# A change to a kernel

A Trainium2 kernel in Tile. Each change is traced through the code before it is run; then its result is given, and at the end why.

## The inputs

The reference program's inputs, by name, type and shape:

~~~text
L0_attn_x: float32 [8, 1024, 512]
L0_attn_W1: float32 [512, 3072]
L0_attn_b1: float32 [3072]
L0_attn_W2: float32 [1024, 512]
L0_attn_b2: float32 [512]
L0_attn_init_h: float32 [1024]
L0_ffn_gate_w: float32 [512, 32]
L0_ffn_shared_gate_w: float32 [512, 1024]
L0_ffn_shared_up_w: float32 [512, 1024]
L0_ffn_shared_down_w: float32 [1024, 512]
L0_ffn_routed_gate_w: float32 [32, 512, 1024]
L0_ffn_routed_up_w: float32 [32, 512, 1024]
L0_ffn_routed_down_w: float32 [32, 1024, 512]
~~~

## The kernel

This version passes the check below. Parts that the changes do not touch are left out, as marked.

~~~python
from contextlib import ExitStack
import concourse.bass as bass
import concourse.tile as tile
from concourse import mybir
from concourse.masks import make_identity
from concourse._compat import with_exitstack
FP = mybir.dt.float32
I32 = mybir.dt.int32
AF = mybir.ActivationFunctionType
ALU = mybir.AluOpType
AX = mybir.AxisListType
ET = mybir.EngineType
DRAM = bass.MemoryType.DRAM
PSUM = bass.MemoryType.PSUM
P = 128
T = 512
NT = T // P
BL = 32
NA = P // BL
C = 384
CT = C // P
WIDTHS = (
# ... lines 23 to 25 left out
EPS = 1e-5
# ... lines 27 to 44 left out
):
    nc = tc.nc
    B, S, H = x.shape
    N = B * S
    DI = init_h.shape[0]
    E, _, I = rgate_w.shape
    KH = H // P
    NJ = DI // P
    NI = I // P
    NTILE = N // P
    NCHUNK = N // T
    CPS = S // T
    assert len(WIDTHS) == E and max(WIDTHS) <= C and list(WIDTHS) == sorted(WIDTHS, reverse=True)
    KOV = -(-(N - WIDTHS[-1]) // C)
    least = [sum(w + 1 for w in WIDTHS[E - m :]) for m in range(1, E + 1)]
    MAXOV = max(m + 1 + (N - n) // C for m, n in enumerate(least) if n <= N)
    NCOL = (E + MAXOV) * CT
    HA = H // NA
    xf = x.rearrange("b s h -> (b s) h")
    of = out.rearrange("b s h -> (b s) h")
    const = ctx.enter_context(tc.tile_pool(name="const", bufs=1))
    dram = ctx.enter_context(tc.tile_pool(name="dram", bufs=1, space=DRAM))
    xnd = dram.tile([N, H], FP, name="xnd")
    rec1 = dram.tile([N + 1, H], FP, name="rec1")
    rec2 = dram.tile([N + 1, 3 * H], FP, name="rec2")
    def work(name):
        return pools["work"].tile([P, 512], FP, tag="w", name=name)
    pools = {}
    ident = const.tile([P, P], FP, name="ident")
    make_identity(nc, ident)
    ones = const.tile([P, P], FP, name="ones")
    nc.vector.memset(ones, 1.0)
    upper = const.tile([P, P], FP, name="upper")
# ... lines 78 to 82 left out
    def iota(name, n, step, base, cm=0):
        tf = const.tile([P, n], FP, name=name)
        def fill():
            ti = const.tile([P, n], I32, name=name + "_i", tag="iota_i")
            nc.gpsimd.iota(ti, pattern=[[step, n]], base=base, channel_multiplier=cm)
            nc.vector.tensor_copy(tf, ti)
        later.append(fill)
        return tf
    NIO = max(NCOL, P)
# ... lines 92 to 95 left out
    wid = const.tile([P, E], FP, name="wid")
    def widths(first, last):
        for e in range(first, last):
            nc.vector.memset(wid[:, e : e + 1], float(WIDTHS[e]))
    tok = iota("tok", NTILE, P, 0, cm=1)
    mhalf = const.tile([P, NT], FP, name="mhalf")
    nc.vector.memset(mhalf, -0.5)
    gw = const.tile([P, KH, E], FP, name="gw")
    b2b = const.tile([P, H], FP, name="b2b")
    piece = const.tile([P, 1], FP, name="piece")
    carry = const.tile([P, NJ], FP, name="carry")
    rank = const.tile([P, NTILE], FP, name="rank")
    emax = const.tile([P, NTILE], FP, name="emax")
    ovexp = const.tile([P, MAXOV], I32, name="ovexp")
    nov = const.tile([P, 1], I32, name="nov")
    eid = const.tile([P, E], I32, name="eid")
    def expert(where):
        e = nc.values_load(
            where, engines=[ET.SP], min_val=0, max_val=E - 1,
            skip_runtime_bounds_check_because="the numbers of experts, or a count of them, clamped",
        )
        return [w[bass.ds(e, 1)].rearrange("o a b -> (o a) b") for w in (rgate_w, rup_w, rdown_w)]
    class Chunk:
        def __init__(self, alloc, alloc_w, name, cols, fours, width, w_src, whole=False, direct=True):
            self.whole = whole
            self.direct = direct
            self.alloc, self.alloc_w, self.name, self.w_src = alloc, alloc_w, name, w_src
            self.width, self.cols, self.fours = width, cols, fours
            self.wt, self.src = [], None
            self.tiles = [
                (t, min(P, width - t * P)) for t in range(-(-width // P))
            ]
        def weight(self, tag):
            q = "gud".index(tag)
            w = self.alloc_w([P, KH * I], f"{self.name}_w{tag}")
            w = w.rearrange("p (k f) -> p k f", k=(KH, KH, NI)[q])
            self.src = self.src or self.w_src()
            rows = "(k p) f -> p k f" if tag == "d" else "(p k) f -> p k f"
            nc.sync.dma_start(out=w, in_=self.src[q].rearrange(rows, p=P))
            self.wt.append(w)
        def weights(self):
            for tag in "gud":
                self.weight(tag)
# ... lines 139 to 156 left out
        def gather_rest(self):
            self.rest = []
            for t, n in self.tiles:
                r = self.alloc([P, 3 * H], "rest", f"{self.name}_rest{t}")
                nc.gpsimd.indirect_dma_start(
                    out=r[:n, :], out_offset=None, in_=rec2[:, :],
                    in_offset=bass.IndirectOffsetOnAxis(ap=self.cols(t)[:n, :], axis=0),
                )
                self.rest.append(r)
# ... lines 166 to 191 left out
            def down(j, h):
                for m in range(KH):
                    nc.tensor.matmul(
                        accs[m][:, :W], lhsT=wd[:, j, m * P : (m + 1) * P], rhs=h[:, :W],
                        start=(j == 0), stop=(j == NI - 1),
                    )
# ... lines 198 to 205 left out
                            start=(k == 0), stop=(k == KH - 1),
                        )
                sig = alloc([P, C], "sig", f"{name}_sig{j}")
                nc.scalar.activation(sig[:, :W], g[:, :W], AF.Sigmoid)
                h = alloc([P, C], "h", f"{name}_h{j}")
                nc.vector.tensor_tensor(sig[:, :W], sig[:, :W], g[:, :W], ALU.mult)
                nc.vector.tensor_tensor(h[:, :W], sig[:, :W], u[:, :W], ALU.mult)
                if last is not None:
                    down(*last)
                last = (j, h)
                for step in between.get(j, ()):
                    step()
            down(*last)
            if self.direct:
                self.yT = alloc([P, KH, C], "yT", f"{name}_yT")
                for m in range(KH):
                    if m % 2:
                        nc.vector.tensor_copy(self.yT[:, m, :W], accs[m][:, :W])
                    else:
                        nc.scalar.copy(self.yT[:, m, :W], accs[m][:, :W])
                return
            nb = -(-W // BL)
            self.yT = alloc([P, C // BL, KH, BL], "yT", f"{name}_yT")
            for m in range(KH):
                nc.vector.transpose(
                    self.yT[:, :nb, m, :],
                    accs[m][:, : nb * BL].rearrange("p (b c) -> p b c", c=BL),
                )
        def store(self):
            nb = -(-self.width // BL)
            self.y = ydram[next(yturn) % len(ydram)]
            rows = self.y.rearrange("(b c) (a d) -> a c b d", c=BL, a=NA)
            for a in range(NA):
                nc.sync.dma_start(
                    out=rows[a, :, :nb, :],
                    in_=self.yT[a * BL : (a + 1) * BL, :nb].rearrange("p b m r -> p b (m r)"),
                )
        def fetch(self):
            rows, self.y = self.y, []
            for t, n in self.tiles:
                y = self.alloc([P, H], "y", f"{self.name}_y{t}")
                nc.sync.dma_start(out=y[:n, :], in_=rows[t * P : t * P + n, :])
                self.y.append(y)
        def sums(self, t):
            if t >= len(self.tiles):
                return
            n = self.tiles[t][1]
            name, alloc, r = self.name, self.alloc, self.rest[t]
            z = r[:n, 2 * H :]
            if self.direct:
                y = work(f"{name}_tb{t}")
                for m in range(KH):
                    nc.tensor.transpose(
                        y[:n, m * P : (m + 1) * P], self.yT[:, m, t * P : t * P + n], ident
                    )
                nc.vector.tensor_tensor(z, y[:n, :], z, ALU.add)
            else:
                zv = z.rearrange("p (m a r) -> p m a r", a=NA, r=BL)
                y = self.y[t][:n, :].rearrange("p (a m r) -> p m a r", a=NA, r=BL)
                nc.vector.tensor_tensor(zv, y, zv, ALU.add)
            sg = alloc([P, H], "s", f"{name}_s{t}")
            nc.scalar.activation(sg[:n, :], z, AF.Sigmoid)
            self.gate = getattr(self, "gate", {})
            self.gate[t] = z, sg
        def bias(self, t):
            if t < len(self.tiles):
                n, r = self.tiles[t][1], self.rest[t]
                nc.vector.tensor_tensor(r[:n, H : 2 * H], r[:n, H : 2 * H], b2b[:n, :], ALU.add)
        def finish(self, t):
            if t >= len(self.tiles):
                return
            n, col, r = self.tiles[t][1], self.cols(t), self.rest[t]
            z, sg = self.gate[t]
            nc.vector.tensor_tensor(z, z, sg[:n, :], ALU.mult)
            nc.vector.tensor_tensor(z, z, r[:n, H : 2 * H], ALU.mult)
            nc.vector.tensor_tensor(z, z, r[:n, :H], ALU.add)
            nc.gpsimd.indirect_dma_start(
                out=of[:, :], out_offset=bass.IndirectOffsetOnAxis(ap=col[:n, :], axis=0),
                in_=z, in_offset=None, bounds_check=N - 1, oob_is_err=False,
            )
    accs = []
    ydram = [dram.tile([C, H], FP, name=f"ydram{q}") for q in range(3)]
    yturn = iter(range(E))
    NW = 7
    turn = iter(range(3 * E))
    def alloc_w(shape, name):
        i = next(turn) % NW
        return pools["wa" if i < 4 else "wb"].tile(shape, FP, tag=f"w{i}", name=name)
    def alloc2(shape, tag, name):
        bufs = {"xs": 2 * CT, "xsT": 2, "sig": 2, "h": 3, "y": 3, "s": 2, "yT": 2, "rest": CT + 2}
        pool = pools["in" if tag in ("xs", "xsT") else "by"]
        return pool.tile(shape, FP, tag=tag, name=name, bufs=bufs[tag])
    chunks = [
        Chunk(
            alloc2, alloc_w, f"e{e}",
            lambda t, e=e: pools["idx"][:, e * CT + t : e * CT + t + 1],
            lambda t, b, e=e: pools["fours"][:, b, e * CT + t : e * CT + t + 1],
            WIDTHS[e], lambda e=e: expert(eid[0:1, e : e + 1]), e == 0, e == E - 1,
        )
        for e in range(E)
    ]
    NP = DI // (2 * P)
    JOBS = [
        (int(pair), kind)
        for word in "0fih 1fih 0gu 2fih 1gu 3fih 2gu 3gu".split()
        for pair, kinds in [(word[0], word[1:])] for kind in kinds
    ]
    JC = len(JOBS)
    SC = 7 * JC
    NJOB = NCHUNK * JC
    HT = T // 2
    KQ = KH // 2
    cols = {
        "f": (W1, DI), "i": (W1, 2 * DI), "h": (W1, 0), "g": (sgate_w, 0), "u": (sup_w, 0),
    }
    sdram = [dram.tile([P, 4 * KQ * P], FP, name=f"sdram{q}") for q in range(JC)]
    c1 = ExitStack()
    hp = c1.enter_context(tc.tile_pool(name="hp", bufs=1))
    xp = c1.enter_context(tc.tile_pool(name="xp", bufs=5))
    op = c1.enter_context(tc.tile_pool(name="op", bufs=1))
    sm = c1.enter_context(tc.tile_pool(name="sm", bufs=2))
    one = c1.enter_context(tc.tile_pool(name="one", bufs=1))
    ps_u = c1.enter_context(tc.tile_pool(name="ps_u", bufs=1, space=PSUM))
    pools["work"] = c1.enter_context(tc.tile_pool(name="ps_p", bufs=1, space=PSUM))
    order = ExitStack()
    order.enter_context(tc.manual_schedule())
    cj = ExitStack()
    jp = cj.enter_context(tc.tile_pool(name="jp", bufs=2, side="right"))
    ps_b = cj.enter_context(tc.tile_pool(name="ps_b", bufs=3, space=PSUM, side="right"))
    ps_x = cj.enter_context(tc.tile_pool(name="ps_x", bufs=1, space=PSUM, side="right"))
    now = 0
    steps = {}
    def at(slot, what, *args):
        assert slot >= now
        steps.setdefault(slot, []).append(lambda: what(*args))
    xnTs = {}
    class Prep:
        def __init__(self, c):
            self.c = c
            self.xs = {}
        def load(self, t):
            i = self.c * NT + t
            x_t = xp.tile([P, H], FP, tag="x", name=f"x{i}")
            nc.sync.dma_start(out=x_t, in_=xf[i * P : (i + 1) * P, :])
            self.xs[t] = x_t
        def stats(self, t):
            i = self.c * NT + t
            if t == 0:
                self.mv = sm.tile([P, NT, 2], FP, tag="mv", name=f"mv{self.c}")
                self.rs = sm.tile([P, NT], FP, tag="rs", name=f"rs{self.c}")
            st = sm.tile([P, 6], FP, tag="st", name=f"st{i}")
            nc.vector.bn_stats(st, self.xs[t])
            nc.vector.bn_aggr(self.mv[:, t, :], st)
        def variance(self, t, n):
            nc.vector.tensor_scalar(
                self.rs[:, t : t + n], self.mv[:, t : t + n, 1], EPS, None, ALU.add
            )
        def spread(self, t, n):
            rs = self.rs[:, t : t + n]
            nc.gpsimd.tensor_tensor(rs, rs, mhalf[:, :n], ALU.pow)
        def keep(self):
            rows = slice(self.c * T, (self.c + 1) * T)
            nc.sync.dma_start(out=rec2[rows, :H], in_=xf[rows, :])
        def normal(self, t):
            nc.vector.tensor_scalar(
                self.xs[t], self.xs[t], self.mv[:, t, 0:1], self.rs[:, t : t + 1],
                ALU.subtract, ALU.mult,
            )
        def store(self, t):
            i = (self.c * NT + t) * P
            nc.sync.dma_start(out=xnd[i : i + P, :], in_=self.xs[t])
        def pieces(self, t):
            i = (self.c * NT + t) * P
            x = self.xs[t] = xp.tile([P, NA, H // NA], FP, tag="x", name=f"xq{self.c * NT + t}")
            rows = xnd[i : i + P, :].rearrange("(b c) (a d) -> a c b d", c=BL, a=NA)
            for a in range(NA):
                nc.sync.dma_start(out=x[a * BL : (a + 1) * BL, :, :], in_=rows[a])
        def turn(self, t):
            if t == 0:
                xnTs[self.c] = jp.tile([P, KH, T], FP, tag="xnT", name=f"xnT{self.c}")
            nc.vector.transpose(
                xnTs[self.c][:, :, t * P : (t + 1) * P].rearrange("p k (b c) -> p b k c", c=BL),
                self.xs[t].rearrange("p b (r k) -> p b k r", k=KH),
            )
        def again(self, t):
            i = (self.c * NT + t) * P
            self.xs[t] = xp.tile([P, H], FP, tag="x", name=f"xr{self.c * NT + t}")
            nc.sync.dma_start(out=self.xs[t], in_=xnd[i : i + P, :])
        def transpose(self, t):
            if t == 0:
                xnTs[self.c] = jp.tile([P, KH, T], FP, tag="xnT", name=f"xnT{self.c}")
            if t > 1:
                tp = work(f"tp{self.c * NT + t}")
            else:
                tp = ps_x.tile([P, 512], FP, tag=f"x{t}", name=f"tp{t}")
            for k in range(KH):
                nc.tensor.transpose(
                    tp[:, k * P : (k + 1) * P], self.xs[t].rearrange("p (q k) -> p k q", k=KH)[:, k, :], ident
                )
            nc.scalar.copy(
                xnTs[self.c][:, :, t * P : (t + 1) * P],
                tp.rearrange("p (k q) -> p k q", k=KH),
            )
        def router(self):
            lgp = work(f"lgp{self.c}")
            for k in range(KH):
                nc.tensor.matmul(
                    lgp[k * E : (k + 1) * E, :], lhsT=gw[:, k, :], rhs=xnTs[self.c][:, k, :],
                    start=True, stop=True, tile_position=(0, k * E),
                )
            self.lgT = xp.tile([P, T], FP, tag="x", name=f"lgT{self.c}")
            nc.scalar.copy(self.lgT, lgp)
        def logits(self):
            self.ps = work(f"lgt{self.c}")
            for t in range(NT):
                nc.tensor.transpose(
                    self.ps[:, t * P : (t + 1) * P], self.lgT[:, t * P : (t + 1) * P], ident
                )
        def choose(self):
            c = self.c
            lg = self.lgT[:, : NT * E].rearrange("p (t e) -> p t e", t=NT)
            nc.vector.tensor_reduce(
                lg, self.ps.rearrange("p (t k e) -> p t e k", t=NT, k=KH), AX.X, ALU.add
            )
            self.top = top = sm.tile([P, NT], FP, tag="top", name=f"top{c}")
            nc.vector.tensor_reduce(top, lg, AX.X, ALU.max)
            oh = sm.tile([P, NT, E], FP, tag="oh", name=f"oh{c}")
            nc.vector.tensor_tensor(
                oh, lg, top.unsqueeze(2).to_broadcast([P, NT, E]), ALU.is_equal
            )
            nc.vector.tensor_tensor(
                oh, oh, desc.unsqueeze(1).to_broadcast([P, NT, E]), ALU.mult
            )
            nc.vector.tensor_reduce(emax[:, c * NT : (c + 1) * NT], oh, AX.X, ALU.max)
        def score(self):
            self.sc = sm.tile([P, NT], FP, tag="sc", name=f"sc{self.c}")
            nc.scalar.activation(self.sc, self.top, AF.Sigmoid)
        def scale(self, t):
            i = self.c * NT + t
            xn = self.xs.pop(t)
            nc.vector.tensor_scalar(xn, xn, self.sc[:, t : t + 1], None, ALU.mult)
            at(now + 2, lambda: nc.sync.dma_start(out=rec1[i * P : (i + 1) * P, :], in_=xn))
        def plan(self, g):
            g += 50 if self.c == 1 else 0
            for t in range(NT):
                at(g + 2 + 2 * t, self.load, t)
                at(g + 16 + 2 * t, self.stats, t)
                at(g + 32 + 2 * t, self.normal, t)
                at(g + 35 + 2 * t, self.store, t)
                at(g + 43 + 2 * t, self.pieces, t)
                at(g + 50 + 2 * t, self.turn, t)
                at(g + 72 + 2 * t, self.again, t)
                at(g + 86 + t, self.scale, t)
            at(g + 12, self.keep)
            at(g + 24, self.variance, 0, NT)
            at(g + 28, self.spread, 0, NT)
            at(g + 66, self.router)
            at(g + 72, self.logits)
            at(g + 76, self.choose)
            at(g + 80, self.score)
    first = Prep(0)
    for t in range(NT):
        first.load(t)
    vrow = const.tile([4 * NJ, P], FP, name="vrow")
    nc.sync.dma_start(out=vrow[0 : 3 * NJ, :], in_=b1.rearrange("(c p) -> c p", p=P))
    nc.sync.dma_start(out=vrow[3 * NJ :, :], in_=init_h.rearrange("(c p) -> c p", p=P))
    natural = {}
    def load(n):
        p, kind = JOBS[n % JC]
        src, base = cols[kind]
        base += p * 2 * P
        w = natural[n] = jp.tile([P, KH, 2 * P], FP, tag="nat", name=f"nat{n}", bufs=4)
        nc.sync.dma_start(
            out=w, in_=src[:, base : base + 2 * P].rearrange("(p k) f -> p k f", p=P)
        )
    for n in range(3):
        load(n)
    nc.sync.dma_start(out=gw, in_=gate_w.rearrange("(p k) e -> p k e", p=P))
    def zero_rows():
        for a in range(NA):
            nc.vector.memset(piece[a * BL : (a + 1) * BL, :], float(a))
        nc.sync.dma_start(out=b2b, in_=b2.unsqueeze(0).to_broadcast([P, H]))
        zrow = op.tile([1, H], FP, tag="ea", name="zrow")
        nc.vector.memset(zrow, 0.0)
        nc.gpsimd.dma_start(out=rec1[N : N + 1, :], in_=zrow)
        for q in range(3):
            nc.gpsimd.dma_start(out=rec2[N : N + 1, q * H : (q + 1) * H], in_=zrow)
    at(30, zero_rows)
    at(4, later[0])
    for k, fill in enumerate(later[1:]):
        at(36 + 4 * k, fill)
    for k in range(4):
        at(60 + 3 * k, widths, k * E // 4, (k + 1) * E // 4)
    def blocks(n):
        w = natural[n]
        return [w[:, k : k + KQ, m : m + P] for m in (0, P) for k in (0, KQ)]
    sums = {}
    def sum_tile(n):
        sums[n] = jp.tile([P, 4, KQ, P], FP, tag="sums", name=f"sums{n}", bufs=3)
    def combine(n, q):
        if q == 0:
            sum_tile(n)
        s = sums[n]
        A11, A12, A21, A22 = blocks(n)
        if q == 0:
            nc.gpsimd.tensor_tensor(s[:, 0], A21, A22, ALU.add)
        elif q == 1:
            nc.vector.tensor_tensor(s[:, 1], s[:, 0], A11, ALU.subtract)
        elif q == 3:
            nc.gpsimd.tensor_tensor(s[:, 3], A12, s[:, 1], ALU.subtract)
        else:
            nc.vector.tensor_tensor(s[:, 2], A11, A21, ALU.subtract)
    def save(n):
        nc.sync.dma_start(
            out=sdram[n % JC][:, :], in_=sums[n].rearrange("p s k f -> p (s k f)")
        )
    def fetch(n):
        sum_tile(n)
        nc.sync.dma_start(
            out=sums[n].rearrange("p s k f -> p (s k f)"), in_=sdram[n % JC][:, :]
        )
    for n in range(NJOB):
        if n >= 3:
            at(7 * (n - 2) + 2, load, n)
        if n >= JC:
            at(7 * (n - 2) + 4, fetch, n)
        else:
            for q, s in ((0, 0), (2, 2), (1, 4), (3, 7)):
                at(7 * n + s, combine, n, q)
            at(7 * n + 10, save, n)
    tsum = {}
    def t_sum(c, q):
        b = xnTs[c]
        B11, B12, B21, B22 = (
            b[:, k : k + KQ, m : m + HT] for k in (0, KQ) for m in (0, HT)
        )
        o = jp.tile([P, KQ, HT], FP, tag=f"t{q}", name=f"t{q}_{c}", bufs=1)
        l, r = {
            1: lambda: (B12, B11), 2: lambda: (B22, tsum[c, 1]),
            3: lambda: (B22, B12), 4: lambda: (B21, tsum[c, 2]),
        }[q]()
        nc.vector.tensor_tensor(o, l, r, ALU.subtract)
        tsum[c, q] = o
    for c in range(1, NCHUNK):
        for q, s in ((1, -5), (2, -2), (3, 3), (4, 8)):
            at(SC * c + s, t_sum, c, q)
    outs, banks = {}, {}
    def out_of(n):
        c, q = divmod(n, JC)
        p, kind = JOBS[q]
        outs[n] = jp.tile([P, 2, T], FP, tag="out", name=f"{kind}{c}_{p}", bufs=7)
        return outs[n]
    def bias(n, block):
        p, kind = JOBS[n % JC]
        col = "hfi".index(kind) * NJ + 2 * p + block
        return vec[:, col : col + 1]
    def plain(n, s):
        kind = JOBS[n % JC][1]
        for m in (s, s + 1) if s == 6 else (s,):
            block, k = divmod(m, KH)
            if k == 0 and n:
                banks[n, block] = ps_b.tile([P, 512], FP, tag="b", name=f"b{block}_{n}")
            ps = banks[n, block]
            part = slice(0 if n else HT, T)
            nc.tensor.matmul(
                ps[:, part], lhsT=natural[n][:, k, block * P : (block + 1) * P],
                rhs=xnTs[0][:, k, part], start=(k == 0), stop=(k == KH - 1),
            )
            if k == KH - 1:
                o = outs[n] if block else out_of(n)
                if kind in "gu":
                    nc.scalar.copy(o[:, block, :], ps)
                else:
                    nc.scalar.activation(o[:, block, :], ps, AF.Identity, bias=bias(n, block))
    def first_half():
        for block in range(2):
            ps = banks[0, block] = ps_b.tile([P, 512], FP, tag="b", name=f"b{block}_0")
            for k in range(KH):
                nc.tensor.matmul(
                    ps[:, :HT], lhsT=natural[0][:, k, block * P : (block + 1) * P],
                    rhs=xnTs[0][:, k, :HT], start=(k == 0), stop=(k == KH - 1),
                )
    def multiply(name, n):
        c = n // JC
        kind = JOBS[n % JC][1]
        A11, A12, A21, A22 = blocks(n)
        S = sums.get(n)
        b = xnTs[c]
        def B(k, m):
            return b[:, k * KQ : (k + 1) * KQ, m * HT : (m + 1) * HT]
        lhs, rhs, bank = {
            "P1": lambda: (A11, B(0, 0), "b"),
            "P2": lambda: (A12, B(1, 0), "a"),
            "P3": lambda: (S[:, 3], B(1, 1), "c"),
            "P4": lambda: (A22, tsum[c, 4], "b"),
            "P5": lambda: (S[:, 0], tsum[c, 1], "c"),
            "P6": lambda: (S[:, 1], tsum[c, 2], "b"),
            "P7": lambda: (S[:, 2], tsum[c, 3], "b"),
        }[name]()
        new = name in ("P1", "P2", "P5")
        if new:
            if bank == "b":
                ps = ps_b.tile([P, 512], FP, tag="b", name=f"b{n}")
            else:
                ps = ps_x.tile([P, 512], FP, tag=f"x{(n + (bank == 'a')) % 2}", name=f"{bank}{n}")
            banks[n, bank] = ps
        ps = banks[n, bank][:, :HT]
        for k in range(KQ):
            nc.tensor.matmul(
                ps, lhsT=lhs[:, k, :], rhs=rhs[:, k, :],
                start=(new and k == 0), stop=(k == KQ - 1),
                skip_group_check=True,
            )
        def part(tag, bufs):
            o = jp.tile([P, HT], FP, tag=tag, name=f"{tag}{n}", bufs=bufs)
            outs[n, tag] = o
            return o
        def evict(o, block):
            if block is None or kind in "gu":
                nc.scalar.copy(o, ps)
            else:
                nc.scalar.activation(o, ps, AF.Identity, bias=bias(n, block))
        if name == "P1":
            out_of(n)
            evict(part("p1", 2), 0)
            return
        o = outs[n]
        def join(eng, out, *tags):
            l, r = (outs.pop((n, tag)) for tag in tags)
            at(now + 1, lambda: eng.tensor_tensor(out, l, r, ALU.add))
        if name == "P2":
            evict(part("a", 2), None)
            join(nc.vector, o[:, 0, :HT], "a", "p1")
        elif name == "P5":
            evict(part("p5", 2), None)
        elif name == "P6":
            evict(part("u2", 2), 0)
        elif name == "P3":
            evict(part("c", 2), None)
            join(nc.vector, o[:, 0, HT:], "c", "u2")
        elif name == "P7":
            evict(part("u3", 2), 1)
            join(nc.vector if c == NCHUNK - 1 else nc.gpsimd, o[:, 1, HT:], "u3", "p5")
        elif name == "P4":
            evict(o[:, 1, :HT], 1)
            natural.pop(n)
    ORDER = (("P1", 0), ("P4", 2), ("P5", 0), ("P7", 1), ("P2", 0), ("P6", 0), ("P3", 0))
    rnn_h, ffn_h = {}, {}
    class Cell:
        def __init__(self, c, p):
            self.c, self.p = c, p
        def tmp(self, tag):
            return jp.tile([P, 2, T], FP, tag=tag, name=f"{tag}{self.c}_{self.p}", bufs=1)
        def size(self, v, tag):
            n = JC * self.c + JOBS.index((self.p, "f"))
            self.f, self.i, self.h = (outs[n + q] for q in range(3))
            t = self.tmp(tag)
            setattr(self, "l" + v, t)
            nc.scalar.activation(t, getattr(self, v), AF.Abs)
        def exp(self, v):
            v = getattr(self, v)
            nc.scalar.activation(v, v, AF.Exp, scale=-1.0)
        def log(self, v):
            v = getattr(self, v)
            nc.scalar.activation(v, v, AF.Ln, bias=ones[:, 0:1])
        def difference(self):
            self.d = d = self.lf
            nc.vector.tensor_tensor(d, d, self.li, ALU.subtract)
        def less(self):
            d = self.d
            nc.vector.scalar_tensor_tensor(d, self.i, 0.0, d, ALU.min, ALU.add)
        def more(self):
            d = self.d
            nc.vector.scalar_tensor_tensor(d, self.f, 0.0, d, ALU.min, ALU.subtract)
        def gate(self, v, sign):
            nc.scalar.activation(getattr(self, v), self.d, AF.Sigmoid, scale=sign)
        def sigmoid(self):
            self.e = self.tmp("m")
            nc.scalar.activation(self.e, self.h, AF.Sigmoid)
        def positive(self):
            nc.scalar.activation(self.h, self.h, AF.Relu)
        def value(self):
            nc.vector.scalar_tensor_tensor(self.h, self.e, 0.5, self.h, ALU.min, ALU.add)
        def weighed(self):
            nc.vector.tensor_tensor(self.f, self.f, self.h, ALU.mult)
        def scan(self, s):
            c, p = self.c, self.p
            j = 2 * p + s
            if s == 0:
                rnn_h[c, p] = hp.tile([P, 2, T], FP, tag="r", name=f"h{c}_{p}", bufs=5)
# ... lines 696 to 703 left out
        def plan(self):
            g = SC * self.c + 7 * JOBS.index((self.p, "f"))
            for slot, what, *args in (
                (24, self.size, "f", "d"), (25, self.exp, "lf"), (26, self.size, "i", "m"),
                (28, self.exp, "li"), (29, self.log, "lf"), (31, self.log, "li"),
                (32, self.difference), (33, self.less), (34, self.more),
                (36, self.gate, "i", 1.0), (37, self.gate, "f", -1.0),
                (39, self.sigmoid), (40, self.positive),
                (42, self.value), (43, self.weighed), (45, self.scan, 0), (47, self.scan, 1),
            ):
                at(g + slot, what, *args)
    class Hidden:
        def __init__(self, c, p):
            self.c, self.p = c, p
            self.n = JC * c + JOBS.index((p, "g"))
        def sigmoid(self):
            self.sig = jp.tile([P, 2, T], FP, tag="m", name=f"ssig{self.c}_{self.p}", bufs=1)
            nc.scalar.activation(self.sig, outs[self.n], AF.Sigmoid)
        def silu(self):
            nc.vector.tensor_tensor(self.sig, self.sig, outs[self.n], ALU.mult)
        def up(self):
            h = hp.tile([P, 2, T], FP, tag="s", name=f"sh{self.c}_{self.p}", bufs=6)
            nc.vector.tensor_tensor(h, self.sig, outs[self.n + 1], ALU.mult)
            ffn_h[self.c, self.p] = h
        def plan(self):
            g = 7 * self.n
            at(g + 25, self.sigmoid)
            at(g + 28, self.silu)
            at(g + 30, self.up)
    for c in range(NCHUNK):
        if c + 1 < NCHUNK:
            Prep(c + 1).plan(SC * c)
        for p in range(NP):
            Cell(c, p).plan()
            Hidden(c, p).plan()
    HC = H // 2
    UNIT = ("P1", "P2", "P6", "P5", "P7", "P3", "P4")
    tdram = {}
    def out_block(half, k, m):
        w = (W2, sdown_w)[half].rearrange("(q k p) f -> p q k f", k=2, p=P)
        return w[:, :, k, m * HC : (m + 1) * HC]
    def out_tile(name):
        return op.tile([P, NP, HC], FP, tag="wo", name=name, bufs=3)
    out_blks = {}
    def out_load(half, k, m):
        tag, bufs = (("r", 5), ("s", 6))[half]
        w = hp.tile([P, NP, HC], FP, tag=tag, name=f"wo{half}_{k}{m}", bufs=bufs)
        nc.sync.dma_start(out=w, in_=out_block(half, k, m))
        out_blks.setdefault(half, []).append(w)
    def out_sum(half, q):
        B11, B12, B21, B22 = out_blks[half][:4]
        l, r = {
            1: lambda: (B12, B11), 3: lambda: (B22, B12),
            2: lambda: (B22, out_blks[half][4]), 4: lambda: (B21, out_blks[half][5]),
        }[q]()
        o = out_tile(f"ot{half}_{q}")
        nc.vector.tensor_tensor(o, l, r, ALU.subtract)
        if q in (1, 2):
            out_blks[half].append(o)
        d = tdram[half, q] = dram.tile([P, NP * HC], FP, name=f"tdram{half}_{q}")
        at(now + 3, lambda: nc.sync.dma_start(out=d[:, :], in_=o.rearrange("p q f -> p (q f)")))
    for half, (a, b) in enumerate(((6, 18), (14, 40))):
        for k in range(4):
# ... lines 767 to 773 left out
    def out_fetch():
# ... lines 775 to 778 left out
        if "far" in pools:
            turn = next(far_turn)
            if turn % 5 < 2:
                o = pools["far"].tile([P, NP, HC], FP, tag="far", name=f"far{turn}")
# ... lines 783 to 793 left out
    HALF = 2 * P
    def out_part(c, half, p):
        h = (rnn_h, ffn_h)[half][c, p]
        return [h[:, k, m * HALF : (m + 1) * HALF] for m in range(2) for k in range(2)]
    def out_combine(c, half, q, p):
        if p == 0:
            out_s[q] = op.tile([P, NP, HALF], FP, tag=f"s{q}", name=f"s{q}_{c}_{half}")
        A11, A12, A21, A22 = out_part(c, half, p)
        o = out_s[q][:, p, :]
        eng, l, r, op_ = {
            1: lambda: (nc.gpsimd, A21, A22, ALU.add),
            2: lambda: (nc.vector, out_s[1][:, p, :], A11, ALU.subtract),
            3: lambda: (nc.gpsimd, A11, A21, ALU.subtract),
            4: lambda: (nc.vector, A12, out_s[2][:, p, :], ALU.subtract),
        }[q]()
        eng.tensor_tensor(o, l, r, op_)
    for c in range(NCHUNK):
        g = SC * (c + 1)
        fast = c == NCHUNK - 1
        for p in range(NP):
            for q in range(1, 5):
                if p == NP - 1:
                    slot = (1, 2, 4, 6)[q - 1]
                else:
                    slot = (110, 112, 122, 132)[q - 1] + p - SC
                at(g + slot, out_combine, c, 0, q, p)
                if fast:
# ... lines 821 to 824 left out
    def out_store(c, half, m, o):
        i = (c * NT + 2 * m) * P
        rows = rec2[i : i + 2 * P, (half + 1) * H : (half + 2) * H]
        nc.sync.dma_start(out=rows.rearrange("(q p) f -> p q f", p=P), in_=o)
    def project_out():
        for n, u in enumerate(units):
            c, half = u
            chain, side = (
                ps_u.tile([P, 2, HC], FP, tag=f"u{(n + k) % 2}", name=f"u{k}_{n}")
                for k in range(2)
            )
            o = [op.tile([P, 2, H], FP, tag=f"o{m}", name=f"o{half}_{c}_{m}") for m in range(2)]
            part = {}
            def evict(name, ps):
                t = part[name] = op.tile([P, 2, HC], FP, tag="e" + name[0], name=f"{name}_{n}")
                nc.scalar.copy(t, ps)
            for name in UNIT:
                w = out_w.pop((u, name))
                ps = side if name in ("P2", "P5", "P3") else chain
                for q in range(2):
                    for p in range(NP):
# ... lines 846 to 855 left out
                        if q == 1 and p == NP - 1:
                            if name == "P1":
                                evict("a1", ps)
                            elif name == "P2":
                                nc.vector.tensor_tensor(o[0][:, :, :HC], ps, part["a1"], ALU.add)
                            elif name == "P6":
                                evict("a2", ps)
                            elif name == "P5":
                                evict("b5", ps)
                            elif name == "P7":
                                nc.scalar.copy(o[1][:, :, HC:], ps)
                                nc.gpsimd.tensor_tensor(
                                    o[1][:, :, HC:], o[1][:, :, HC:], part["b5"], ALU.add
                                )
                            elif name == "P3":
                                nc.vector.tensor_tensor(o[0][:, :, HC:], ps, part["a2"], ALU.add)
                                at(now + 2, out_store, c, half, 0, o[0])
                            else:
                                nc.scalar.copy(o[1][:, :, :HC], ps)
                                at(now + 2, out_store, c, half, 1, o[1])
                            out_fetch()
                        yield
    class Dispatch:
        G = 16
        def big(self, shape, name):
            return xp.tile(shape, FP, tag="x", name=name)
        def bc(self, ap, n):
            return ap.unsqueeze(2).to_broadcast([P, ap.shape[1], n])
        def rep(self, ap, n):
            return ap.unsqueeze(1).to_broadcast([P, n, ap.shape[1]])
        run = None
        oos = []
        def ranks(self, q):
            G = self.G
# ... lines 890 to 906 left out
            self.run = sm.tile([P, E], FP, name=f"run{q}", tag="run")
# ... lines 908 to 937 left out
        def places(self):
            one, ps = self.one, self.totals
            def col(name):
                return one.tile([E, 1], FP, name=name)
            def row(name, n=E):
                return one.tile([E, n], FP, name=name)
            def total(of, name):
                c = col(name)
                nc.vector.tensor_reduce(c, of, AX.X, ALU.add)
                return c
# ... lines 948 to 994 left out
            self.where = where = one.tile([P, E], FP, name="where")
# ... lines 996 to 1013 left out
        def slots(self):
            one, G = self.one, self.G
            where = one.tile([P, NTILE], FP, name="wheres")
# ... lines 1017 to 1026 left out
            def integer(name, src, *by):
                i = one.tile([P, NTILE], I32, name=name + "_i", tag="int", bufs=2)
                nc.vector.tensor_scalar(i, src, *by)
                f = one.tile([P, NTILE], FP, name=name, tag="as" + name)
                nc.vector.tensor_copy(f, i)
                return f
            both = one.tile([P, NTILE], I32, name="both")
# ... lines 1034 to 1049 left out
            slot = one.tile([P, NTILE], I32, name="slot")
# ... lines 1051 to 1055 left out
            self.cell = one.tile([P, NTILE], I32, name="cell")
            nc.vector.tensor_copy(self.cell, col)
            yield
        NTAB = 8
        def clear(self):
            self.tabs = [
                dram.tile([P * NCOL, 1], FP, name=f"tab{k}") for k in range(self.NTAB)
            ]
            empty = self.big([P, NCOL], "empty")
            nc.vector.memset(empty, float(N))
            for tab in self.tabs:
                nc.sync.dma_start(out=tab.rearrange("(p c) o -> p (c o)", p=P), in_=empty)
        def enter(self, i):
            nc.gpsimd.indirect_dma_start(
                out=self.tabs[i % self.NTAB][:, :],
                out_offset=bass.IndirectOffsetOnAxis(ap=self.cell[:, i : i + 1], axis=0),
                in_=tok[:, i : i + 1], in_offset=None,
            )
        def collect(self):
            n = self.NTAB // 2
            self.two = [self.big([P, 2, NCOL], f"two{k}") for k in range(n)]
            for k, tab in enumerate(self.tabs):
                nc.sync.dma_start(
                    out=self.two[k // 2][:, k % 2, :],
                    in_=tab.rearrange("(p c) o -> p (c o)", p=P),
                )
        def merge(self, which):
            two = self.two
            if which < 2:
                nc.vector.tensor_tensor(two[which], two[which], two[which + 2], ALU.min)
            elif which == 2:
                nc.vector.tensor_tensor(two[0], two[0], two[1], ALU.min)
            else:
                nc.vector.tensor_tensor(two[0][:, 0, :], two[0][:, 0, :], two[0][:, 1, :], ALU.min)
                nc.vector.tensor_copy(pools["idx"], self.two[0][:, 0, :])
                self.table = dram.tile([P, NCOL], FP, name="table")
                nc.sync.dma_start(out=self.table[:, :], in_=two[0][:, 0, :])
        def numbers(self, half):
            f = self.big([P, 2, NCOL], f"number{half}")
            rows = self.table.rearrange("(b c) q -> c b q", c=BL)[:, 2 * half : 2 * half + 2, :]
            for a in range(NA):
                nc.sync.dma_start(out=f[a * BL : (a + 1) * BL, :, :], in_=rows)
            at(now + 3, lambda: nc.vector.tensor_scalar(
                pools["fours"][:, 2 * half : 2 * half + 2, :], f, float(NA), piece[:, 0:1],
                ALU.mult, ALU.add,
            ))
    for t in range(NT):
        first.stats(t)
        first.variance(t, 1)
        first.spread(t, 1)
        if t:
            first.normal(t - 1)
            first.transpose(t - 1)
        if t == 2:
            first_half()
    first.normal(NT - 1)
    first.transpose(NT - 1)
    vps = work("vps")
    nc.tensor.transpose(vps[:, : 4 * NJ], vrow, ident[: 4 * NJ, : 4 * NJ])
    vec = const.tile([P, 4 * NJ], FP, name="vec")
    nc.vector.tensor_copy(vec, vps[:, : 4 * NJ])
    bias_h, bias_f, bias_i = (vec[:, g * NJ : (g + 1) * NJ] for g in range(3))
    h0 = vec[:, 3 * NJ :]
    ginit = const.tile([P, NJ], FP, name="ginit")
    ge = const.tile([P, NJ], FP, name="ge")
    nc.vector.tensor_scalar(ge, h0, 0.0, None, ALU.min)
    nc.scalar.activation(ge, ge, AF.Exp)
    nc.vector.tensor_scalar(ginit, ge, 1.0, None, ALU.add)
    nc.vector.reciprocal(ginit, ginit)
    nc.vector.tensor_tensor(ge, ge, ginit, ALU.mult)
    nc.vector.scalar_tensor_tensor(ginit, h0, 0.0, ge, ALU.max, ALU.add)
    at(8, first.keep)
    at(5, first.router)
    at(8, first.logits)
    at(11, first.choose)
    at(14, first.score)
    for t in range(NT):
        at(15 + t, first.scale, t)
    d = Dispatch()
    d.one = one
    GC = d.G // NT
    def spread_out(gen):
        if next(gen, gen) is not gen:
            at(now + 1, spread_out, gen)
    at(SC + 100, d.clear)
    for q in range(NCHUNK // GC - 1):
        at(SC * (GC * (q + 1) - 2) + 94, lambda q=q: spread_out(d.ranks(q)))
    last = SC * (NCHUNK - 1)
    def table():
        for part in (d.ranks(NCHUNK // GC - 1), d.places(), d.slots()):
            yield from part
        first = max(now + 3, last - 2)
        end = first + (11 * NTILE) // 5
        for i in range(NTILE):
            at(first + (11 * i) // 5, d.enter, i)
        at(end + 4, d.collect)
        for which in range(4):
            at(end + 13 + which, d.merge, which)
        at(max(end + 17, END + 1), chunks[0].gather_in)
        for half in range(2):
            at(max(end + 20, END + 4) + half, d.numbers, half)
    at(last - SC + 94, lambda: spread_out(table()))
    fill = project_out()
    PER = len(UNIT) * NP * 2
    END = SC * NCHUNK + 18
    RATE = 7 / 3
    filled = 0
    def due(slot):
        c, s = divmod(slot, SC)
        if c == 0:
            return 0
        s -= 1
        if c == NCHUNK:
            return int(2 * (c - 1) * PER + min(max(RATE * s, 0), 2 * PER))
        part = min(max(s / 62, 0), 1) + min(max((s - 62) / 74, 0), 1)
        return int((2 * (c - 1) + part) * PER)
    for k in range(3):
        at(SC - 12 + 2 * k, out_fetch)
    for now in range(END):
        name, back = ORDER[now % 7]
        n = now // 7 - back
        if now < SC:
            plain(now // 7, now % 7)
        elif JC <= n < NJOB:
            multiply(name, n)
        for step in steps.pop(now, ()):
            step()
        while filled < due(now):
            next(fill)
            filled += 1
    cj.close()
    ix = ctx.enter_context(tc.tile_pool(name="ix", bufs=1, side="right"))
    pools["idx"] = ix.tile([P, NCOL], I32, name="idx")
    pools["fours"] = ix.tile([P, NA, NCOL], I32, name="fours")
    c2 = ExitStack()
    pools["wa"] = c2.enter_context(
        tc.tile_pool(name="wa", bufs=1, side="right", reuse_waits="tile")
    )
    pools["in"] = c2.enter_context(
        tc.tile_pool(name="in2", bufs=2, side="right", reuse_waits="tile")
    )
    ps_w = ctx.enter_context(
        tc.tile_pool(name="ps_w", bufs=4, space=PSUM, side="right", reuse_waits="tile")
    )
    pools["far"] = c1.enter_context(tc.tile_pool(name="far", bufs=2, side="right"))
    for _ in range(2):
        out_fetch()
    chunks[0].weight("g")
    k = 0
    while filled < 2 * NCHUNK * PER:
        now += 1
        for step in steps.pop(now, ()):
            step()
        while filled < due(now):
            next(fill)
            filled += 1
        k += 1
        if k in (6, 26):
            chunks[0].weight("ud"[k // 26])
    next(fill, None)
    while steps:
        now += 1
        for step in steps.pop(now, ()):
            step()
    pools["work"] = ps_w
    for t in range(CT):
        chunks[0].transpose(t)
    c1.close()
    pools["acc"] = ctx.enter_context(
        tc.tile_pool(name="ps_acc", bufs=4, space=PSUM, reuse_waits="tile")
    )
    for m in range(KH):
        acc = pools["acc"].tile([P, H], FP, tag="acc", name=f"acc{m}")
        nc.vector.memset(acc, 0.0)
        accs.append(acc)
    with ExitStack() as c3:
        pools["wb"] = c3.enter_context(tc.tile_pool(name="wb", bufs=1, reuse_waits="tile"))
        pools["by"] = c3.enter_context(tc.tile_pool(name="by", bufs=2, reuse_waits="tile"))
        chunks[1].weights()
        chunks[1].gather_in()
        for e, chunk in enumerate(chunks):
            between = {j: [] for j in range(NI)}
            if e:
                before = chunks[e - 1]
                between[0].append(before.store)
                between[1].append(before.fetch)
                for t in range(CT):
                    between[1 + t].append(lambda t=t: before.bias(t))
                    between[3 + t].append(lambda t=t: before.sums(t))
                    between[4 + t].append(lambda t=t: before.finish(t))
            if e + 2 < E:
                between[1].append(lambda: chunks[e + 2].weight("g"))
                between[2].append(chunks[e + 2].gather_in)
            if e + 1 < E:
                for t in range(CT):
                    between[5 + t].append(lambda t=t: chunks[e + 1].transpose(t))
            between[6].append(chunk.gather_rest)
            if e + 2 < E:
                between[7] += [lambda q=q: chunks[e + 2].weight(q) for q in "ud"]
            if e == E - 1:
                for t in range(CT):
                    between[7].append(lambda t=t: chunk.bias(t))
            chunk.compute(between)
        for step in (chunks[-1].sums, chunks[-1].finish):
            for t in range(CT):
                step(t)
    order.close()
    c2.close()
    with tc.tile_pool(name="wo", bufs=3) as wo, tc.tile_pool(name="so", bufs=3) as so:
        n = nc.values_load(
            nov[0:1, 0:1], min_val=0, max_val=MAXOV,
            skip_runtime_bounds_check_because="a sum of at most MAXOV comparisons of counts that sum to N",
        )
        with tc.For_i(0, n, 1) as i:
            ci = so.tile([P, CT], I32, tag="ci", name="ci")
            nc.vector.tensor_copy(ci, pools["idx"][:, bass.ds(i * CT + E * CT, CT)])
            cf = so.tile([P, NA, CT], I32, tag="cf", name="cf")
            nc.vector.tensor_copy(cf, pools["fours"][:, :, bass.ds(i * CT + E * CT, CT)])
            def alloc(shape, tag, name):
                return so.tile(shape, FP, tag=tag, name=name)
            chunk = Chunk(
                alloc, lambda shape, name: wo.tile(shape, FP, tag="w", name=name), "ov",
                lambda t: ci[:, t : t + 1], lambda t, b: cf[:, b, t : t + 1], C,
                lambda: expert(ovexp[0:1, bass.ds(i, 1)]),
            )
            chunk.weights()
            chunk.gather_in()
            chunk.gather_rest()
            for t in range(CT):
                chunk.transpose(t)
            chunk.compute({})
            for t in range(CT):
                chunk.bias(t)
                chunk.sums(t)
                chunk.finish(t)
_INS = [
# ... lines 1292 to 1295 left out
_OUTS = [((8, 1024, 512), "float32")]
def kernel(**inputs):
# ... lines 1298 to 1304 left out
    for name in _INS:
        a = _np.ascontiguousarray(inputs[name])
        arrays[f"in_{name}_dram"] = a
        args.append(nc.dram_tensor(f"in_{name}_dram", a.shape, _mybir.dt.from_np(a.dtype), kind="ExternalInput").ap())
    for i, (shape, dtype) in enumerate(_OUTS):
        dt = _mybir.dt.from_np(_np.dtype(dtype))
        args.append(nc.dram_tensor(f"out_{i}_dram", shape, dt, kind="ExternalOutput").ap())
# ... lines 1312 to 1317 left out
~~~

## The check

Each version is built for the chip and then run in the instruction-level simulator with its race detector on. The run must end, and the outputs must be finite and agree with the reference within bounds. A version can fail by a data race, a semaphore race, a deadlock, NaN or inf, wrong values, a read of memory that it has not written, or a refusal by the build. The simulator fills memory that was never written with NaN and refuses most reads of bytes that still belong to an earlier tile. Tile gives a tile its slot at its first write; tiles of one tag take their slots in the order in which the code first writes them, while other ready work may be reordered; a deadlock over slots is found when the kernel is built. The race detector takes semaphore waits and drains, with what follows from them, as order. Queue order serves between TensorE's matmuls and transposes, except in the row-tile case below; on another engine it does not order a compute instruction's write after an earlier compute instruction's read, whatever the distance. It also counts as data races, when nothing orders them, two engines on one PSUM bank and 32-partition quadrant, reads included; two matmuls from different row tiles of one tiling mode into one bank and quadrant; and two Pool instructions in which different Q7 cores both read or both write the same 16 partitions, the cores being counted from each operand's start partition. A wait on an engine's compute instruction covers its earlier compute instructions. Most reads of SBUF or PSUM bytes last written under another tensor's name are refused, padding included.

## Change 1, to the kernel above

~~~diff
--- before.py
+++ after.py
@@ -313,6 +313,7 @@
     JC = len(JOBS)
     SC = 7 * JC
     NJOB = NCHUNK * JC
+    NPL = 3
     HT = T // 2
     KQ = KH // 2
     cols = {
@@ -530,9 +531,9 @@
         if n >= JC:
             at(7 * (n - 2) + 4, fetch, n)
         else:
-            for q, s in ((0, 0), (2, 2), (1, 4), (3, 7)):
-                at(7 * n + s, combine, n, q)
-            at(7 * n + 10, save, n)
+            for q, s in ((0, 1), (2, 3), (1, 5), (3, 8)):
+                at(7 * max(n - 1, 0) + s, combine, n, q)
+            at(max(7 * n + 4, 10), save, n)
     tsum = {}
     def t_sum(c, q):
         b = xnTs[c]
@@ -546,6 +547,8 @@
         }[q]()
         nc.vector.tensor_tensor(o, l, r, ALU.subtract)
         tsum[c, q] = o
+    for q in range(1, 5):
+        at(5 + 3 * q, t_sum, 0, q)
     for c in range(1, NCHUNK):
         for q, s in ((1, -5), (2, -2), (3, 3), (4, 8)):
             at(SC * c + s, t_sum, c, q)
@@ -1174,9 +1177,9 @@
     for now in range(END):
         name, back = ORDER[now % 7]
         n = now // 7 - back
-        if now < SC:
+        if now < 7 * NPL:
             plain(now // 7, now % 7)
-        elif JC <= n < NJOB:
+        if NPL <= n < NJOB:
             multiply(name, n)
         for step in steps.pop(now, ()):
             step()
~~~

### Trace

1. The diff, in order.
 - `NPL = 3`: a new constant, with no buffer.
 - Combines of jobs 0..19 move to `7 * max(n - 1, 0)` + 1, 3, 5, 8, and saves to `max(7 * n + 4, 10)`. Touched: `nat` (4 slots), `sums` (3 slots), `sdram`.
 - `t_sum(0, q)` is added at slots 8, 11, 14, 17. Touched: tags `t1`..`t4` (1 slot each) and a read of `xnTs[0]`.
 - Main loop: `plain` runs only for `now < 21`, and `multiply` for every n from 3. Touched: PSUM tags `b` (3), `x0`, `x1`; SBUF tags `out` (7), `p1`, `a`, `p5`, `u2`, `c`, `u3`.

2. Sizes. The word list gives 3+3+2+3+2+3+2+2 = 20, so JC = 20 and SC = 140. N = 8192, so NCHUNK = 16. H = 512, so KH = 4 and KQ = 2.

3. Slots of `multiply`, from `ORDER`: P1 at 7n, P5 at 7n+2, P2 at 7n+4, P6 at 7n+5, P3 at 7n+6, P7 at 7n+10, P4 at 7n+15. For `now` 0..20 the largest n is 2, so only `plain` runs. At 21 comes P1 of job 3. Window 3 has n = 1 for P4 and n = 2 for P7, both refused by `NPL <= n`. The first P7 is at 31 and the first P4 at 36. No job is done twice or halfway: `plain` ends job 2 at slot 20, where `s == 6` takes m = 6 and 7.

4. Does each job find its weight sums written? Job 3: `load` at 9; combines q0 at 15, q2 at 17, q1 at 19, q3 at 22. Readers: P5 reads `S[:, 0]` at 23, P6 `S[:, 1]` at 26, P3 `S[:, 3]` at 27, P7 `S[:, 2]` at 31. Generally q3 is at 7n+1, before P3 at 7n+6, and the load at 7n-12 precedes q0 at 7n-6. Jobs 0, 1 and 2 are loaded before the loop, so q0 at slots 1, 1 and 8 has data. q1 reads `s[:, 0]` two combines later, and q3 reads `s[:, 1]` after q1. Each read follows its write in program order, with Tile's wait.

5. Is `sums`, with 3 slots, reused too soon? Jobs 0 and 1 take tiles at slot 1, job 2 at 8, job 3 at 15. Job 3 takes job 0's slot, whose last reader is the save at 10. Job 4 at 22 follows job 1's save at max(11, 10) = 11. Middle: job n allocates at 7n-6; job n-3 ended with P7 at 7n-11. The turn into chunk 1: job 19 allocates at 127 over job 16 (P7 at 122); `fetch(20)` at 130 over job 17 (P7 at 129); `fetch(21)` at 137 over 18 (136); `fetch(22)` at 144 over 19 (143). Every release is already in the order, so no slot deadlock comes from here.

6. `save` against its writers and `fetch`. Job 0 is saved at 10 after q3 at 8; job 1 at 11 after 8; job 2 at 18 after 15; job 19 at 137 after 134. `fetch(20)` at 130 reads `sdram[0]` saved at 10, and `fetch(39)` comes far after 137. The Trainium skill's DMA page says a queue does not order a read after an earlier DMA's write; the completion wait on the DRAM tile, traced by Tile as for any tile, does that.

7. `nat` with 4 slots. `load(4)` at 16 replaces job 0: `plain` to 6, q3 at 8. `load(5)` at 23 replaces job 1 (13). `load(6)` at 30 replaces job 2 (`plain` 20, q3 15). `load(7)` at 37 replaces job 3, whose P4 is at 36. In general the load is at 7n-12 against P4 at 7(n-4)+15 = 7n-13: one slot apart and the right way round. `natural.pop(n)` runs in P4, after the last `blocks(n)` at 7n+15; combines ended at 7n+1, so no KeyError follows.

8. The new `tsum[0, q]`. `xnTs[0]` is filled by the four `first.transpose` calls before the loop. q = 1 at 8, q = 2 at 11 reads `tsum[0, 1]`, q = 3 at 14, q = 4 at 17 reads `tsum[0, 2]`. First readers: P5 23, P6 26, P7 31, P4 36. With one slot each, is the handover to chunk 1 safe? `t_sum(1, 1)` is at 135, and P5 of job 19 is also at 135. The loop calls `multiply` before `steps.pop(now)`, so the read is issued first. Likewise 138 against P6 at 138, 143 against P7 at 143, 148 against P4 at 148. All four hold by that order. `tsum[1, 2]` at 138 still reads `tsum[1, 1]`.

9. `xnTs`, two slots: chunk 0's is last read by P3 of job 19 at 139; `xnTs[2]` is first written at 140+50 = 190. `xnTs[1]` is turned at 100..106 into the second slot.

10. PSUM. Plain jobs take two `b` tiles each, the last at slot 18 (k = 0 of block 1 in job 2), evicted by slot 20. P1 of job n holds its bank from 7n to P4 at 7n+15, and job n+3 comes at 7n+21, so three banks suffice. `x0`/`x1`: the prologue used them for `tp0` and `tp1`, copied out before. P5 of job 3 takes `x1` at 23, P2 takes `x0` at 25; job 4's P5 takes `x0` at 30 and P2 takes `x1` at 32, after P3 of job 3 evicted `x1` at 27. No other printed line in slots 21..139 takes `ps_x`.

11. Accumulation. The PSUM page of the Trainium skill says a start clears the bits of its bank and quadrants and that a matmul without it adds where the bit is set. P1 starts bank `b`, then P6, P7 and P4 add; P5 starts bank `c` and P3 adds; P2 is alone. No other group starts in those banks meanwhile. ScalarE reads the partial sums between them, with a semaphore each side from Tile.

12. Outputs. `out` is complete at 7n+15. Cell (0, 1) has idx 3, g = 21: `size` reads f at 45 (complete 36) and i at 47 (complete 43), and `sigmoid` reads h at 60 (complete 50). Hidden (0, 0), n = 6: g half at 67 (complete 57), u half at 70..72 (complete 64). Is the 7-slot ring respected, now that P1 calls `out_of(n)` 3 slots earlier than `plain` and the first write of `out` is P2's join at 7n+5? Job 7 first writes its tile at 54, after job 0's cell ends with `scan` at 45 and 47. Job 10, first written at 75, follows cell (0, 1)'s scan at 68. The body of `scan` is partly left out, but its slots are printed. The narrowest gap between job n's first write and the last reader of job n-7 is seven slots.

13. Temporaries `p1`, `a`, `p5`, `u2`, `c`, `u3`, two slots each: `p5` is written at 7n+2 and joined at 7n+11; job n+2 writes at 7n+16. `join` pops immediately, when both tags exist. For c = 0, P7's join goes to GpSimd, all operands in SBUF, so it is legal. `bias` reads `vec`, written before the loop.

14. Values: chunk 0's block formula is the one `multiply` uses for c > 0, on the same sums that `save` stores and with float32 operands. Space: no new tag, shape or bufs.

15. Forecast. The riskiest new accesses are the one-slot `tsum[0, q]` tiles at 135..148, closed by `multiply(name, n)` standing before `for step in steps.pop(now, ())`. The next is the `nat` reuse with P4 at 36 before the load at 37. Nothing remains open in the printed lines; a pass is expected.

Verdict before the run: it passes the check (chance of passing: 92 in 100).

### Result

The version passed the check.

## Why change 1 passed

A near version read memory that it had not written, or went out of bounds:

~~~text
RuntimeError: Attempt to read data for sbuf tensor sums0_237 (id: 43) accessed memory that's partially uninitialized
~~~

From that version to this one:

~~~diff
--- before.py
+++ after.py
@@ -534,5 +534,5 @@
             for q, s in ((0, 1), (2, 3), (1, 5), (3, 8)):
                 at(7 * max(n - 1, 0) + s, combine, n, q)
-            at(7 * n + 4, save, n)
+            at(max(7 * n + 4, 10), save, n)
     tsum = {}
     def t_sum(c, q):
~~~

The change could most easily have broken at job 0's save. The new slots put the combines of jobs 1 to 19 six slots earlier, but job 0 has no earlier window, and its combines move one slot later. Its combines run at slots 1 (q0), 3 (q2), 5 (q1) and 8 (q3), the same slots as job 1's.

The near version saved at `7 * n + 4`. For job 0 that is slot 4, when only `s[:, 0]` and `s[:, 2]` had been written. `save` reads all four parts of `sums[0]`, so `s[:, 1]` and `s[:, 3]` were still unwritten. This matches the message, which names `sums0_237` and says "partially uninitialized".

In this version `at(max(7 * n + 4, 10), save, n)` puts job 0's save at 10, two slots after q3. Job 1 is saved at 11, also after 8. From job 1 on, q3 is at 7n+1 and the save at 7n+4, so only job 0 needed the `max`.

The deciding rule comes from the code and the message: Tile's dependencies follow the order in which the code issues the instructions, so a read issued before its writer has nothing to wait for.

The other new hand-overs also hold: `tsum[0, q]` is read by `multiply` before the same slot's `t_sum(1, q)`, and P4 of job 3 at 36 precedes `load(7)` at 37.

On a chip. No chip run of this version is shown, and a pass in the simulator leaves that open.

The trace in hindsight. The forecast was right. Step 6 decided it: "Job 0 is saved at 10 after q3 at 8; job 1 at 11 after 8". The near version broke the first half of that, for job 0 (its job 1 was also saved at 11), though step 15 ranks the `tsum` and `nat` reuse as riskiest instead. There is a harmless slip in step 12: the u half is read only at 72, by `up`, while `silu` at 70 reads the g half. Recounted: P7 at 7n+10, P4 at 7n+15, the `sums` hand-overs 129/130, 136/137 and 143/144, and the `tsum` slots 135, 138, 143 and 148. Step 12 relies on `scan`, whose body is partly left out; its slots are printed. The pass settles, for the simulator, the DRAM wait that step 6 took for granted, and the `out` ring of step 12.

To carry over. When a hand-scheduled change shifts producers by a clamped offset such as `max(n - 1, 0)`, compute the slots of the clamped first trip separately and check that every part of the tile is written before the first whole-tile read.
